# A change to a kernel

A Trainium2 kernel in raw Bass. Each change is traced through the code before it is run; then its result is given, and at the end why.

## The inputs

The reference program's inputs, by name, type and shape:

~~~text
x: float32 [3125, 64]
src: int32 [100000]
dst: int32 [100000]
edge_attr_64: float32 [100000, 64]
L0_gnn_Wq: float32 [64, 256]
L0_gnn_Wk: float32 [64, 256]
L0_gnn_Wv: float32 [64, 256]
L0_gnn_Wo: float32 [256, 64]
L0_gnn_gamma: float32 [64]
L0_gnn_beta: float32 [64]
L1_gnn_W0: float32 [3, 64, 64]
L1_gnn_b0: float32 [64]
L1_gnn_W1: float32 [3, 64, 64]
L1_gnn_b1: float32 [64]
L2_gnn_W1: float32 [64, 128]
L2_gnn_b1: float32 [128]
L2_gnn_ln_g: float32 [128]
L2_gnn_ln_b: float32 [128]
L2_gnn_W2: float32 [128, 64]
L2_gnn_b2: float32 [64]
L2_gnn_eps: float32 [1]
L3_gnn_fc_w: float32 [64, 64]
L3_gnn_attn_w: float32 [1, 128]
~~~

## The kernel

This version passes the check below. Parts that the changes do not touch are left out, as marked.

~~~python
from contextlib import ExitStack
import numpy as np
import concourse.bass as bass
import concourse.mybir as mybir
F32 = mybir.dt.float32
BF16 = mybir.dt.bfloat16
I32 = mybir.dt.int32
I16 = mybir.dt.int16
ALU = mybir.AluOpType
ACT = mybir.ActivationFunctionType
AX = mybir.AxisListType
P = 128
# ... lines 13 to 15 left out
H = 4
NB = -(-N // P)
# ... lines 18 to 20 left out
T = 8
GE = TP * T
G = E // GE
W = 40
SUB = 16
# ... lines 26 to 30 left out
Q = 4
# ... lines 32 to 81 left out
    def __init__(self, eng, sem, base=0):
        self.eng, self.sem, self.base, self.n = eng, sem, base, 0
# ... lines 84 to 92 left out
def over(ap, shape):
# ... lines 94 to 110 left out
def front(nc, I, S, sb, sem):
# ... lines 112 to 120 left out
    KQ = 4
# ... lines 122 to 127 left out
    X, tmp = (take(NB * D).rearrange(blocks, b=NB) for _ in range(2))
# ... lines 129 to 142 left out
    HT = take(KQ * P).rearrange("p (q c) -> p q c", q=KQ)
# ... lines 144 to 175 left out
    edges = sb("f_edges", [P, G, 5, T], F32)[:, :, :, :]
# ... lines 177 to 186 left out
    S.clears = 1 + NB
    upto = lambda b: LATE + b * (C2 - LATE) // NB
    with nc.Block() as block:
        @block.sync
        def _(sp):
            sp.dma_start(src.rearrange("p (c t) -> p c t", t=TC), I["src"].rearrange("(c p t) -> p c t", p=TP, t=TC)).then_inc(q["src"], 16)
            sp.wait_ge(q["pads"], 3)
            for raw, to, done in ((I["src"], srcT, q["srcT"]), (I["dst"], dstT, q["dstT"])):
                cut = (TB - 1) * P * TP
                sp.dma_start(to[:, 0:TB - 1, :], raw[0:cut].rearrange("(c r e) -> r c e", r=P, e=TP)).then_inc(done, 16)
                sp.dma_start(to[0:TL, TB - 1, :], raw[cut:E].rearrange("(r e) -> r e", e=TP)).then_inc(done, 16)
            sp.dma_start(X[:, 0:NB - 1, :], I["x"][0:(NB - 1) * P, :].rearrange("(b p) f -> p b f", p=P)).then_inc(q["x"], 16)
            sp.dma_start(X[0:LAST, NB - 1, :], I["x"][(NB - 1) * P:N, :]).then_inc(q["x"], 16)
            sp.dma_start(dg1[0:G, :], I["dst"].rearrange("(g e) -> g e", g=G)).then_inc(q["dgrp1"], 16)
            for k, w in enumerate((I["L0_gnn_Wq"], I["L0_gnn_Wk"], I["L0_gnn_Wv"])):
                sp.dma_start(Wt[0:D, k, :], w).then_inc(q["w"], 16)
            sp.dma_start(Wo[0:D, :, :], I["L0_gnn_Wo"].rearrange("(h c) o -> c h o", h=H)).then_inc(q["w"], 16)
            sp.dma_start(dst.rearrange("p (c t) -> p c t", t=TC), I["dst"].rearrange("(c p t) -> p c t", p=TP, t=TC)).then_inc(q["dst"], 16)
            sp.dma_start(dg[0:C2, :], I["dst"].rearrange("(g e) -> g e", g=C2)).then_inc(q["dgrp"], 16)
            sp.wait_ge(q["zero"], 1)
            sp.dma_start(S.zrow.unsqueeze(0), zrow[0:1, 0:ROW]).then_inc(q["stored"], 16)
            sp.dma_start(S.rt[:, :, 0:PAD], zrow[:, 0:H * PAD].rearrange("p (h n) -> p h n", h=H)).then_inc(q["stored"], 16)
            sp.wait_ge(q["pairs"], 1)
            sp.dma_start(S.pairs.rearrange("(c p t) k -> p c (t k)", p=TP, t=TC),
                         pairs.rearrange("p (c t) k -> p c (t k)", t=TC)).then_inc(q["stored"], 16)
            sp.wait_ge(q["stored"], 16 * STORES)
        @block.gpsimd
        def _(g):
# ... lines 215 to 253 left out
        def _(v):
# ... lines 255 to 347 left out
            def firsts():
# ... lines 349 to 352 left out
                v.tensor_copy(dB[0:C2, :], gm[0:C2, 6:7].to_broadcast([C2, P])).then_inc(q["nw"], 1)
            def items2():
# ... lines 355 to 371 left out
                v.sem_inc(q["items"], 1)
# ... lines 373 to 410 left out
            v.sem_inc(q["rows"], 1)
# ... lines 412 to 424 left out
        def _(act):
            def clear(c0, c1):
                act.dma_start(S.sorted[c0 * SLOTS:c1 * SLOTS, :].rearrange("(c p r) w -> p c (r w)", p=P, r=SLOTS // P),
                              zrow.unsqueeze(1).to_broadcast([P, c1 - c0, ZL])).then_inc(S.cleared, 16)
# ... lines 429 to 443 left out
            act.dma_start(S.h0.rearrange("(b p) f -> p b f", p=P), Hn).then_inc(q["stored"], 16)
# ... lines 445 to 447 left out
            act.wait_ge(q["edges"], 1)
            act.dma_start(S.edges.rearrange("p g k t -> p (g k t)"), edges[0:TP].rearrange("p g k t -> p (g k t)")).then_inc(q["stored"], 16)
            def kept(b0, b1):
                act.wait_ge(q["rt"], b1)
                for half in range(2):
                    for k in range(2):
                        act.dma_start(S.rt[half * D:(half + 1) * D, k:H:2, PAD + b0 * P:PAD + b1 * P],
                                      RT[k * D:(k + 1) * D, :, b0 * P:b1 * P]).then_inc(q["stored"], 16)
            for b in range(NB + 1):
                if b < NB:
# ... lines 458 to 460 left out
                    act.copy(HT[0:D, b % KQ, :], S.bank[2 + b % 2][0:D, 0:P]).then_inc(q["ht"], 1)
# ... lines 462 to 467 left out
                if b == 9:
                    act.wait_ge(q["items1"], 1)
                    act.dma_start(S.items.rearrange("(p c) k -> p (c k)", p=P), item1.rearrange("p c k -> p (c k)")).then_inc(q["stored"], 16)
                if b == 16:
                    kept(0, 15)
                if b == 22:
                    act.wait_ge(q["items"], 1)
                    act.dma_start(S.items2.rearrange("(p c) k -> p (c k)", p=P), item.rearrange("p c k -> p (c k)")).then_inc(q["stored"], 16)
            kept(15, NB)
            act.wait_ge(q["pos"], 1)
            act.dma_start(S.pos, pos_all).then_inc(q["stored"], 16)
        @block.tensor
        def _(pe):
# ... lines 481 to 558 left out
            pe.wait_ge(q["rows"], 1)
# ... lines 560 to 562 left out
def bring_half(nc, I, S, sp, c, hf):
    part = slice(hf * HALF, (hf + 1) * HALF)
    by_edge = "(p t) f -> p t f"
    sp.dma_start(S.load[0:TP, hf, :, 0:D], I["edge_attr_64"][bass.ds(c * CE, CE), :].rearrange(by_edge, t=TC)[:, part, :]
                 ).then_inc(S.landed[hf], 16)
    with nc.allow_non_contiguous_dma(reason="two node numbers behind each row of features"):
        sp.dma_start(S.load[0:TP, hf, :, D:D + 2], S.pairs[bass.ds(c * CE, CE), :].rearrange(by_edge, t=TC)[:, part, :]
                     ).then_inc(S.landed[hf], 16)
    sp.dma_start(S.to[:, hf, :], S.pos[:, bass.ds(c * TC + hf * HALF, HALF)]).then_inc(S.landed[hf], 16)
def attend(nc, I, S, sb, sem):
    HT = T // 2
    spot = sb("spot", [P, Q, 2], I32)
    rwin = sb("rwin", [P, 2, H, W], F32)
    hsrc = sb("hsrc", [P, Q, T, D], F32)
    hT = sb("hT", [P, HT, TP], F32)
    lo = sb("lo", [P, 2, T, P], BF16)
    hot = sb("hot", [P, T, SK], BF16)
    prod = sb("prod", [P, T, H, SUB], F32)
    at = sb("at", [P, T, SUB], BF16)
    AO = sb("AO", [P, T, H, SUB], F32)
    edges = sb("edges", [P, Q, 5, T], F32)
# ... lines 584 to 590 left out
    score, expo, attn = (small[0:TP, k, :] for k in range(2, 5))
    q = {n: sem("a_" + n) for n in (
        "rwin0", "rwin1", "zero", "spot_free",
        "lo", "squares", "lo_free", "hot", "hot_free", "turned", "moved", "scores", "scores_free", "soft", "expo", "ao", "ao_free", "carrier",
        "edges_free", "counted", "count_free", "u", "u_free", "zeros", "proj", "proj_free", "own")}
    spotted, landed = ([sem(f"a_{n}{s}") for s in range(Q)] for n in ("spot", "edges"))
    got = [[sem(f"a_got{s}{hf}") for hf in range(2)] for s in range(Q)]
    STEPS = 8
    half = NB * NP // 2
    third1, third2 = 32000, 64000
    SEEN = OFF[-1] + SUB
    FIRST = (0, next(t for t in range(T) if OFF[t] * NB + SK > HK))
    assert OFF[0] == 0 and all(OFF[t + 1] <= OFF[t] + SUB for t in range(T - 1)) and W // 2 < SEEN < W and OFF[FIRST[1]] <= W // 2
    assert T * H * SUB == 512 and 2 * D == P and Q % 2 == 0
    def scores_at(odd, r):
        return S.bank[r][0:TP, odd * HT * H * SUB:(odd + 1) * HT * H * SUB]
    def quads_of(eng):
        return eng.value_load(S.count[0:1, 1:2], min_val=1, max_val=P * IC // Q - 1)
    with nc.Block() as block:
        @block.sync
        def _(sp):
            n = quads_of(sp)
            def begin(i, s):
                g = sp.value_load(S.items[bass.ds(i, 1), 0:1], min_val=0, max_val=G - 1)
                sp.wait_ge(q["spot_free"], i + 1)
                sp.dma_start(spot[:, s, :], S.items[bass.ds(i, 1), :].to_broadcast([P, 2])).then_inc(spotted[s], 16)
                sp.wait_ge(q["lo"], i + 1)
                sp.wait_ge(q["edges_free"], i + 1)
                sp.dma_start(edges[0:TP, s, :, :], S.edges[:, bass.ds(g, 1)].rearrange("p g k t -> p (g k) t")).then_inc(landed[s], 16)
            with sp.Fori(0, n) as j:
                for s in range(Q):
                    begin(j * Q + s, s)
            begin(n * Q, 0)
            sp.wait_ge(S.cleared, 16 * S.clears)
            r = sp.value_load(S.ovn[0:1, 2:3], min_val=0, max_val=E)
            sp.dma_start(S.sorted[bass.ds(r + OVB, P), :], S.zrow[0:ROW].unsqueeze(0).to_broadcast([P, ROW])).then_inc(S.tail, 16)
            sp.wait_ge(S.padded, 1)
            for hf in range(2):
                bring_half(nc, I, S, sp, 0, hf)
        @block.gpsimd
        def _(g):
            g.memset(S.load[:, :, :, :], 0.0).then_inc(S.padded, 1)
            nc.clear_and_free_semaphores(S.before)
            g.memset(hsrc[:, Q - 1, :, :], 0.0).then_inc(q["zeros"], 1)
            g.memset(ones[:, :], 1.0).then_inc(q["zeros"], 1)
            g.memset(AO[:, :, :, :], 0.0).then_inc(q["zeros"], 1)
            g.memset(blank[:, :], 0.0).then_inc(q["zeros"], 1)
            g.memset(S.Apad[:, third2:2 * half].bitcast(F32), 0.0).then_inc(q["zero"], 1)
            with g.Fori(0, quads_of(g)) as j:
                for s in range(Q):
                    i = j * Q + s
                    g.wait_ge(landed[s], j * 16 + 16)
                    g.wait_ge(q["ao_free"], i + 1)
                    g.sem_inc(q["carrier"], 1)
                    for t in range(T):
                        g.indirect_dma_start(out=hsrc[:, s, t, :], out_offset=None, in_=S.h0[:, :],
                                             in_offset=bass.IndirectOffsetOnAxis(ap=edges.bitcast(I32)[:, s, 4, t:t + 1], axis=0)
                                             ).then_inc(got[s][t // HT], 16)
        @block.vector
        def _(v):
            v.sem_inc(q["spot_free"], Q)
            v.sem_inc(q["scores_free"], 4)
            v.sem_inc(q["proj_free"], 1)
            v.sem_inc(q["count_free"], 2)
            first = Own(v, q["own"])
            first.did(v.memset(edges[:, :, :, :], 0.0))
            first.step(v.memset(last[:, :], 0.0))
            v.sem_inc(q["edges_free"], Q)
            v.memset(S.hpw[:, :], 0.0).then_inc(q["zero"], 1)
            v.memset(S.Apad[:, 0:third1].bitcast(F32), 0.0).then_inc(q["zero"], 1)
            v.memset(S.Apad[:, 2 * half:2 * half + PAD], 0.0).then_inc(q["zero"], 1)
            v.wait_ge(q["zero"], 5)
            def place(own, s, seen):
                v.wait_ge(spotted[s], seen)
                v.wait_ge(landed[s], seen)
                own.step(v.tensor_scalar(near[0:TP, :, :], edges[0:TP, s, 0:2, :], spot[0:TP, s, 1:2], None, ALU.subtract))
                own.did(v.scalar_tensor_tensor(key, near[0:TP, 0, :], float(NB), edges[0:TP, s, 2, :], ALU.mult, ALU.add))
            place(first, 0, 16)
            with v.Fori(0, quads_of(v)) as j:
                for s in range(Q):
                    i, odd = j * Q + s, s % 2
                    pair = j * (Q // 2) + s // 2
                    own = Own(v, q["own"], j * (Q * STEPS + Q) + s * STEPS + 2 * (s // 2) + 4)
# ... lines 674 to 676 left out
                    def add_counts(k):
                        w = W // 2 if k == 0 else SEEN - W // 2
                        part = S.Apad[:, 0:NB * NP].rearrange("p (b n) -> p b n", b=NB)[:, :, bass.ds(b + k * (W // 2), w)]
                        seen = S.ps[:, 2048 + 512 * k:2048 + 512 * k + w * NB].rearrange("p (w b) -> p b w", b=NB)
                        v.tensor_tensor(part, part, seen, ALU.add).then_inc(q["count_free"], 1)
# ... lines 682 to 687 left out
                    own.step(v.tensor_tensor(at[0:TP, :, :], S.ramp[0:TP, 0:SUB].unsqueeze(1).to_broadcast([TP, T, SUB]),
                                             over(near[0:TP, 1, :], [TP, T, SUB]), ALU.is_equal))
                    v.wait_ge(q["scores"], i + 2)
                    for r in range(2):
                        v.tensor_tensor(prod[0:TP, r:T:2, :, :], scores_at(odd, r).rearrange("p (u h w) -> p u h w", u=HT, h=H),
                                        at[0:TP, r:T:2, :].unsqueeze(2).to_broadcast([TP, HT, H, SUB]), ALU.mult).then_inc(q["scores_free"], 1)
                    v.wait_ge(q["scores_free"], 2 * i + 6)
                    own.step(v.tensor_reduce(s4, prod[0:TP, :, :, :], AX.X, ALU.add))
                    own.step(v.tensor_reduce(top, s4, AX.X, ALU.max))
                    v.tensor_tensor(s4, s4, over(top, [TP, T, H]), ALU.subtract).then_inc(q["soft"], 1)
                    b = v.value_load(spot[0:1, s, 1:2], min_val=0, max_val=LASTB)
                    if odd == 0:
                        before, b0 = v.value_load(last[0:1, 0:1], min_val=0, max_val=LASTB), b
                    else:
                        own.step(v.tensor_copy(last[:, :], spot[0:1, s, 1:2]))
                    v.sem_inc(q["spot_free"], 1)
                    v.wait_ge(q["hot"], T * i + T)
                    v.sem_inc(q["edges_free"], 1)
                    place(own, (s + 1) % Q, j * 16 + 16 + 16 * ((s + 1) // Q))
                    v.wait_ge(q["expo"], i + 1)
                    own.step(v.tensor_reduce(top, e4, AX.X, ALU.add))
                    own.step(v.reciprocal(top, top))
                    own.step(v.tensor_tensor(a4, e4, over(top, [TP, T, H]), ALU.mult))
                    v.wait_ge(q["ao_free"], i + Q)
                    v.tensor_tensor(AO[0:TP, :, :, :], at[0:TP, :, :].unsqueeze(2).to_broadcast(four),
                                    a4.unsqueeze(3).to_broadcast(four), ALU.mult).then_inc(q["ao"], 1)
# ... lines 714 to 716 left out
                    if odd:
                        v.wait_ge(q["proj"], pair + 2)
                        own.step(v.tensor_tensor(S.hpw[:, bass.ds(before, SEEN)], S.hpw[:, bass.ds(before, SEEN)],
                                                 S.ps[0:D, 3584:3584 + SEEN], ALU.add))
                        v.tensor_tensor(S.hpw[:, bass.ds(b0, SEEN)], S.hpw[:, bass.ds(b0, SEEN)],
# ... lines 722 to 726 left out
            v.tensor_tensor(S.hpw[:, bass.ds(b, SEEN)], S.hpw[:, bass.ds(b, SEEN)], S.ps[0:D, 3584:3584 + SEEN], ALU.add)
        @block.scalar
        def _(act):
            act.sem_inc(q["u_free"], 1)
            act.sem_inc(q["moved"], 2)
            act.sem_inc(q["lo"], Q)
            act.wait_ge(q["zeros"], 4)
            def bring_sums(n, pair, s):
                act.wait_ge(q["u"], n + 1)
                act.wait_ge(q["proj"], pair + 1)
                act.copy(U[:, s, :].rearrange("d (h w) -> d h w", h=H)[:, :, 0:SEEN],
                         S.ps[0:D, 3072:3072 + H * W].rearrange("d (h w) -> d h w", h=H)[:, :, 0:SEEN]).then_inc(q["u_free"], 1)
            nc.scalar.activation(S.Apad[:, third1:third2].bitcast(F32), blank[:, 0:1].to_broadcast([P, (third2 - third1) // 2]), ACT.Copy
                                 ).then_inc(q["zero"], 1)
            def window(s, seen):
                act.wait_ge(spotted[s], seen)
                act.sem_inc(q["carrier"], 1)
                b = act.value_load(spot[0:1, s, 1:2], min_val=0, max_val=LASTB)
                act.dma_start(rwin[:, s % 2, :, :], S.rt[:, :, bass.ds(b, W)]).then_inc(q[f"rwin{s % 2}"], 16)
            def rows(n, s, seen):
                act.wait_ge(landed[s], seen)
                act.wait_ge(q["lo_free"], n + 1)
                for t in range(T):
                    op = nc.scalar.activation(lo[0:TP, s % 2, t, :], S.ramp[0:TP, 0:P], ACT.Square, bias=edges[0:TP, s, 3, t:t + 1])
                op.then_inc(q["squares"], 1)
                act.wait_ge(q["squares"], n + 1)
                nc.scalar.activation(lo[0:TP, s % 2, :, :], lo[0:TP, s % 2, :, :], ACT.Relu, bias=ones[0:TP, :], scale=-1.0).then_inc(q["lo"], 1)
            window(0, 16)
            rows(0, 0, 16)
            with act.Fori(0, quads_of(act)) as j:
                for s in range(Q):
                    i, odd = j * Q + s, s % 2
                    after, seen = (s + 1) % Q, j * 16 + 16 + 16 * ((s + 1) // Q)
                    act.wait_ge(q["turned"], i + 1)
                    act.wait_ge(q["scores"], i + 1)
                    act.copy(hT[:, :, :], S.bank[2 + odd][:, 0:HT * TP].rearrange("p (u e) -> p u e", u=HT)).then_inc(q["moved"], 1)
                    rows(i + 1, after, seen)
                    window(after, seen)
                    bring_sums(i, j * (Q // 2) + s // 2, odd)
                    act.wait_ge(q["soft"], i + 1)
                    nc.scalar.activation(expo, score, ACT.Exp).then_inc(q["expo"], 1)
            n = quads_of(act)
            act.wait_ge(q["rwin0"], n * (Q // 2 * 16) + 16)
            bring_sums(n * Q, n * (Q // 2), 0)
        @block.tensor
        def _(pe):
# ... lines 773 to 789 left out
            def project(pair, c):
# ... lines 791 to 795 left out
                    mm = pe.matmul(to, S.Mo[:, h * D:(h + 1) * D], U[:, 0:c, h * W:h * W + SEEN],
                                   start=(h == 0), stop=(h == H - 1))
                mm.then_inc(q["proj"], 1)
            def turn(n, s, j):
                pe.wait_ge(q["moved"], n + 1)
                for u in range(HT):
                    if u % 2 == 0:
                        pe.wait_ge(got[s][u // 2], j * (16 * HT) + 16 * HT)
                    mm = pe.transpose(S.bank[2 + s % 2][:, u * TP:(u + 1) * TP],
                                      hsrc[0:TP, s, 2 * u:2 * u + 2, :].rearrange("p t f -> p (t f)"), S.ident[0:TP, 0:TP])
                mm.then_inc(q["turned"], 1)
            n = quads_of(pe)
            with pe.Fori(0, n) as j:
                for s in range(Q):
# ... lines 810 to 816 left out
                    for t in range(T):
                        rows = slice(t % 2 * D, t % 2 * D + D)
                        mm = pe.matmul(scores_at(odd, t % 2)[:, t // 2 * H * SUB:(t // 2 + 1) * H * SUB], hT[rows, t // 2, :],
                                       rwin[rows, odd, :, OFF[t]:OFF[t] + SUB], start=True, stop=True, skip_group_check=True)
# ... lines 821 to 843 left out
def split3(nc, own, src, parts):
    v = nc.vector
    own.step(v.tensor_copy(parts[:, :, 0, :], src))
# ... lines 847 to 852 stand in the diff
    work = sb("w_work", [P, 6784], F32)
    view = lambda a, b: work[:, a:b]
    T0, T1, X = (view(k * NB * D, (k + 1) * NB * D).rearrange("p (b f) -> p b f", f=D) for k in range(3))
# ... lines 856 to 876 left out
    load, to = S.load, S.to
# ... lines 878 to 886 left out
    ohg = view(5792, 5792 + SP3 * D // 2).bitcast(BF16)
# ... lines 888 to 895 left out
    spot = view(6510, 6514).bitcast(I32).rearrange("p (s c) -> p s c", s=2)
# ... lines 897 to 906 left out
    omp = view(6340, 6340 + SP3 * D // 2).bitcast(BF16).rearrange("p (d f) -> p d f", d=SP3)
    pidx = S.R[:, 1114:1116]
# ... lines 909 to 915 stand in the diff
    qr = {n: sem("r_" + n) for n in ("sc00", "sc01", "sc10", "sc11", "ready", "carrier")}
    qm = {n: sem("m_" + n) for n in (
        "es0", "es1", "hw0", "hw1", "spot0", "spot1", "const", "consti", "own", "own2", "dl", "bc", "oht", "hg", "x", "hi", "rem", "low", "lo",
        "sc", "seeded", "oes", "oidx", "ohg", "ob", "ob_free", "omsg", "o_free")}
# ... lines 920 to 923 left out
    kept = [sem(f"t_kept{k}") for k in range(len(KEPT) - 1)]
    STAGE = (1, 4, 7)
    counts = S.A.rearrange("p (b k n) -> p b k n", b=NB, k=2)
    AFTER = 16
# ... lines 928 to 934 stand in the diff
        return S.A[:, r * NP + c * P:r * NP + (c + 1) * P]
    def pairs_of(eng):
        return eng.value_load(S.ovn[0:1, 6:7], min_val=1, max_val=-(-(C2 * MAXWIN2 + 1) // 2))
    def rest_of(eng):
        return eng.value_load(S.ovn[0:1, 1:2], min_val=1, max_val=-(-E // P))
    with nc.Block() as block:
        @block.sync
        def _(sp):
            sp.dma_start(T0, S.h0.rearrange("(b p) f -> p b f", p=P)).then_inc(q["h"], 16)
            def both(c):
                for hf in range(2):
                    for r in range(RUNS):
# ... lines 947 to 954 stand in the diff
            sp.dma_start(X[:, 0:NB - 1, :], I["x"][0:(NB - 1) * P, :].rearrange("(b p) f -> p b f", p=P)).then_inc(q["x"], 16)
            sp.dma_start(X[0:LAST, NB - 1, :], I["x"][(NB - 1) * P:N, :]).then_inc(q["x"], 16)
            sp.dma_start(gam[:, 0, :], I["L0_gnn_gamma"].unsqueeze(0).to_broadcast([P, D])).then_inc(q["gam"], 16)
            sp.dma_start(gam[:, 1, :], I["L0_gnn_beta"].unsqueeze(0).to_broadcast([P, D])).then_inc(q["gam"], 16)
            for k, (w, b) in enumerate(((I["L1_gnn_W0"], I["L1_gnn_b0"]), (I["L1_gnn_W1"], I["L1_gnn_b1"]))):
                sp.dma_start(Wc[:, k, :, :], w.rearrange("k i o -> i k o")).then_inc(qc["w"], 16)
                sp.dma_start(bias[:, k, :], b.unsqueeze(0).to_broadcast([P, D])).then_inc(qc["w"], 16)
            sp.dma_start(eps[:, :], I["L2_gnn_eps"].unsqueeze(0).to_broadcast([P, 1])).then_inc(q["gam"], 16)
            with sp.Fori(FEW, AFTER) as c:
                both(c)
            sp.wait_ge(q["turned"], 1)
            sp.dma_start(L.W1[0:D, :], I["L2_gnn_W1"]).then_inc(qc["tail"], 16)
            sp.dma_start(L.W1[D:D + 1, :], I["L2_gnn_b1"].unsqueeze(0)).then_inc(qc["tail"], 16)
            sp.dma_start(L.W2, I["L2_gnn_W2"]).then_inc(qc["tail"], 16)
            sp.dma_start(L.b2, I["L2_gnn_b2"].unsqueeze(0).to_broadcast([P, D])).then_inc(qc["tail"], 16)
            sp.dma_start(L.fc, I["L3_gnn_fc_w"]).then_inc(qc["tail"], 16)
            with nc.allow_non_contiguous_dma(reason="three columns of up to 128 values, once"):
                sp.dma_start(L.att, I["L3_gnn_attn_w"].rearrange("o (k c) -> c (o k)", k=2)).then_inc(qc["tail"], 16)
                sp.dma_start(L.g, I["L2_gnn_ln_g"].unsqueeze(1)).then_inc(qc["tail"], 16)
                sp.dma_start(L.b, I["L2_gnn_ln_b"].unsqueeze(1)).then_inc(qc["tail"], 16)
            with sp.Fori(AFTER, C2 - 1) as c:
                both(c)
            for hf in range(2):
# ... lines 978 to 991 stand in the diff
            g.iota(rampI, pattern=[[1, P]], base=1, channel_multiplier=0).then_inc(qm["consti"], 1)
            g.iota(hiI, pattern=[[P, NB]], base=0, channel_multiplier=0).then_inc(qm["consti"], 1)
            g.iota(pidxI, pattern=[[0, 1]], base=0, channel_multiplier=1).then_inc(qm["consti"], 1)
            g.wait_ge(S.tail, 16)
            with g.Fori(0, C2) as c:
                for hf in range(2):
                    g.wait_ge(S.landed[hf], c * 48 + 48)
                    g.sem_inc(qr["carrier"], 1)
                    for t in range(HALF):
                        g.indirect_dma_start(out=S.sorted, out_offset=bass.IndirectOffsetOnAxis(ap=to[:, hf, t:t + 1], axis=0),
                                             in_=load[:, hf, t, :], in_offset=None).then_inc(qr[f"sc{hf}{t // RUN}"], 16)
                        if t == HALF - 1:
                            g.wait_ge(qr[f"sc{hf}0"], c * (16 * RUN) + 16 * RUN)
                            g.sem_inc(qr["carrier"], 1)
                        elif t == RUN - 1 and hf == 1:
                            g.wait_ge(qr["sc01"], c * (16 * RUN) + 16 * RUN)
                            g.sem_inc(qr["carrier"], 1)
            g.wait_ge(qc["stored"], 48)
            with g.Fori(0, rest_of(g)) as k:
                g.wait_ge(qm["oes"], k * 16 + 16)
                g.sem_inc(qr["carrier"], 1)
                g.tensor_scalar(oidx[:, 0:1], oes[:, D + 1:D + 2], -1.0, 0.0, ALU.add, ALU.max).then_inc(qm["oidx"], 1)
                g.wait_ge(qm["oidx"], k + 1)
                g.sem_inc(qr["carrier"], 1)
                g.indirect_dma_start(out=ohg, out_offset=None, in_=S.h3.rearrange("n s f -> n (s f)"),
                                     in_offset=bass.IndirectOffsetOnAxis(ap=oidx[:, 0:1], axis=0)).then_inc(qm["ohg"], 16)
        @block.tensor
        def _(pe):
# ... lines 1020 to 1045 left out
            for n in range(7):
# ... lines 1047 to 1051 left out
                mm.then_inc(q["all"], 1)
            pe.wait_ge(q["one"], 7)
            for n in range(7):
                w = min(512, NP - 512 * n)
                if n == 6:
                    pe.wait_ge(q["rowc"], 1)
# ... lines 1058 to 1060 left out
                mm.then_inc(q["row"], 1)
            pe.wait_ge(q["rowc"], 7)
# ... lines 1063 to 1089 left out
            def block_of(k, i, m, linear):
# ... lines 1091 to 1102 left out
                mm.then_inc(p["prod"], 1)
# ... lines 1104 to 1181 left out
        def _(act):
            def keep(k):
                r0, r1 = KEPT[k], KEPT[k + 1]
                act.dma_start(S.counts[r0:r1].rearrange("b k p n -> p b k n"), counts[:, r0:r1]).then_inc(kept[k], 16)
            for k in range(3):
                keep(k)
            for n, (i, j, c) in enumerate(groups):
# ... lines 1189 to 1191 left out
                act.copy(S.A[:, i * NP + j * P:i * NP + (j + c) * P], S.bank[n % 3 * 2 + 1][:, 0:c * P]).then_inc(q["back_a"], 1)
            act.wait_ge(q["var"], 1)
            root(nc, st, NB).then_inc(q["root"], 1)
            act.wait_ge(q["store"], 1)
            act.dma_start(S.xs.rearrange("(p b) f -> p b f", p=P), X).then_inc(q["stored"], 16)
            act.wait_ge(q["var2"], 1)
            root(nc, st, NB).then_inc(q["root2"], 1)
            for n in range(7):
                w = min(512, NP - 512 * n)
                act.wait_ge(q["row"], n + 1)
                act.copy(S.hpT[0:1, 512 * n:512 * n + w], S.bank[n % 6][0:1, 0:w]).then_inc(q["rowc"], 1)
            act.wait_ge(q["rdeg"], 1)
            nc.scalar.activation(deg[:, 2, :], deg[:, 1, :], ACT.Sqrt).then_inc(q["rootd"], 1)
# ... lines 1205 to 1209 left out
            def scaled(b, n, m, bank):
                act.wait_ge(cl["y"], n + 1)
                nc.scalar.activation(turnedY[:, m, :], bank[:, 2 * D:3 * D], ACT.Copy, scale=dinv[:, 0, bass.ds(b, 1)]).then_inc(cl["t"], 1)
# ... lines 1213 to 1272 left out
            with act.Fori(0, n) as jj:
                for s in range(2):
                    i = jj * 2 + s
                    for g in range(GN):
# ... lines 1277 to 1281 left out
                        if g == 2:
                            first = base_of(i + 2)
                    bring(i + 2, s, chunk, first)
            for s in range(2):
                act.wait_ge(qm[f"spot{s}"], n * 16 + 16)
# ... lines 1287 to 1290 left out
        def _(v):
            own = Own(v, q["own"])
            v.memset(X[:, NB - 1, :], 0.0).then_inc(q["pads"], 1)
# ... lines 1294 to 1308 left out
            for n in range(7):
                v.wait_ge(q["all"], n + 1)
# ... lines 1311 to 1324 left out
            row = lambda k: gam[:, k, :].unsqueeze(1).to_broadcast(f3)
# ... lines 1326 to 1328 left out
            v.sem_inc(q["store"], 1)
            norm_steps(nc, own, X, T0, T1, st, D, True, turn_of(q, "var2", "root2"))
# ... lines 1331 to 1337 left out
            v.sem_inc(q["rdeg"], 1)
            own.step(v.tensor_scalar(deg[:, 0, :], deg[:, 0, :], 0.0, None, ALU.is_gt))
            v.wait_ge(q["rootd"], 1)
# ... lines 1341 to 1346 left out
            def block(t, b):
                return t[:, bass.ds(b * D, D)]
            def weighed(c, b, n, bank):
                v.wait_ge(cl["t"], n + 1)
                v.tensor_scalar(block(f1, b), bank[:, D:2 * D], dinv[:, 0, bass.ds(b, 1)], None, ALU.mult).then_inc(cl["y1"], 1)
                v.tensor_tensor(block(f0, b), bank[:, 0:D], bias[:, c, :], ALU.add).then_inc(cl["yfree"], 1)
                v.wait_ge(cl["y1"], n + 1)
            def remainder(k, b, src):
                v.wait_ge(cl["hi"], b + NB * k + 1)
                v.tensor_tensor(src, src, pieces[k % 2][:, bass.ds(b * (SP3 * D), D)], ALU.subtract).then_inc(cl["r"], 1)
            def lowest(k, b, src):
                v.wait_ge(cl["mid"], b + NB * k + 1)
                v.tensor_tensor(pieces[k % 2][:, bass.ds(b * (SP3 * D) + 2 * D, D)], src,
                                pieces[k % 2][:, bass.ds(b * (SP3 * D) + D, D)], ALU.subtract).then_inc(cl["lo"], 1)
            def summed(k, i, m, factor, target):
# ... lines 1362 to 1364 left out
                v.wait_ge(p["prod"], b + 1)
# ... lines 1366 to 1370 left out
            for b in range(NB):
# ... lines 1372 to 1375 left out
                if b == NB // 2:
                    v.sem_inc(props[0]["free"], UN)
            lowest(0, NB - 1, turnedY[:, (NB - 1) % UN, :])
            v.wait_ge(q["stored"], 16)
# ... lines 1380 to 1384 left out
            for k in range(4):
                if k == 1:
# ... lines 1387 to 1394 left out
                    v.sem_inc(props[2]["free"], UN)
                    linear(NB // UN, 0)
                else:
# ... lines 1398 to 1403 left out
                    if k != 3:
                        v.sem_inc(props[k + 1]["free"], UN)
            v.scalar_tensor_tensor(diag, S.ident[:, :], eps[:, :], S.ident[:, :], ALU.mult, ALU.add).then_inc(qc["h"], 1)
            v.wait_ge(qc["x"], 16)
            v.wait_ge(props[3]["sum"], NB)
# ... lines 1409 to 1415 left out
            v.wait_ge(qc["stored"], 48)
# ... lines 1417 to 1425 left out
            def begin(i, s, seen):
                mine = Own(v, qm["own"], i * STEPS)
                v.wait_ge(qm[f"spot{s}"], seen)
                v.wait_ge(qm[f"es{s}"], seen)
# ... lines 1430 to 1441 left out
            with v.Fori(0, pairs_of(v)) as jj:
                for s in range(2):
                    i = jj * 2 + s
                    for n in range(GN):
# ... lines 1446 to 1453 left out
                        v.tensor_tensor(lo[:, k, 0:m, :], ramp1b.unsqueeze(1).to_broadcast([P, m, P]),
                                        over(slo[:, s, cols], [P, m, P]), ALU.is_equal).then_inc(qm["lo"], 1)
# ... lines 1456 to 1459 left out
            v.wait_ge(qc["tail"], 128)
# ... lines 1461 to 1467 left out
            with v.Fori(0, rest_of(v)) as k:
# ... lines 1469 to 1471 left out
                def rows(n):
                    v.wait_ge(qm["ob_free"], k * GN + n + 1)
                    m = size(n)
                    v.tensor_tensor(lo[:, n % 2, 0:m, :], ramp1b.unsqueeze(1).to_broadcast([P, m, P]),
                                    over(oslo[:, cols_of(n)], [P, m, P]), ALU.is_equal).then_inc(qm["ob"], 1)
                rows(0)
                rows(1)
                v.wait_ge(qm["ohg"], k * 16 + 16)
# ... lines 1480 to 1492 left out
def mlp(nc, I, S, sem):
    L, X, Z = S.L, S.X, S.Z
    GB = 4
    STEPS = -(-NB // GB)
    W = GB * P
# ... lines 1498 to 1500 left out
    HT = S.R[0:D, W:2 * W]
# ... lines 1502 to 1506 left out
    run, seen = S.rows[:, 0, :], S.rows[:, 1, :].bitcast(BF16).rearrange("p (s n) -> p s n", s=2)
    turned, hidden, back, second, third, last = S.bank[0], (S.bank[1], S.bank[2]), S.bank[3], S.bank[4], S.bank[5], S.bank[6]
    q = {n: sem("l_" + n) for n in (
        "x", "own", "const", "u", "tp", "xt", "hid", "square", "root", "inv", "pre", "ztp", "zt", "sec", "free2", "centred",
        "square3", "root3", "inv3", "htp", "ht", "z", "zdone", "seen", "max", "fct", "wz")}
# ... lines 1512 to 1518 left out
        return bank[:, 0:size(g) * w].rearrange("p (b f) -> p b f", f=w)
# ... lines 1520 to 1526 stand in the diff
                if g >= 1:
# ... lines 1528 to 1533 left out
            def first(g):
# ... lines 1535 to 1541 left out
            def turn_hidden(g):
# ... lines 1543 to 1545 left out
                for n, b in enumerate(blocks(g)):
                    mm = pe.transpose(back[:, n * P:(n + 1) * P], pre[:, n, :], S.ident[:, :])
# ... lines 1548 to 1589 left out
        def _(act):
# ... lines 1591 to 1605 left out
            def hidden_back(g):
# ... lines 1607 to 1609 left out
                nc.scalar.activation(hidT[:, 0:size(g) * P], back[:, 0:size(g) * P], ACT.Relu, bias=L.b, scale=L.g).then_inc(q["zt"], 1)
# ... lines 1611 to 1619 left out
            def last_back(g):
                act.wait_ge(q["htp"], g + 1)
                if g >= 1:
# ... lines 1623 to 1631 stand in the diff
            squares(0)
            act.wait_ge(q["fct"], 1)
            act.copy(L.Wz[:, 0:D], back[0:D, 0:D]).then_inc(q["wz"], 1)
            act.copy(L.Wz[:, D:D + 2], hidden[1][0:D, 0:2]).then_inc(q["wz"], 1)
            for t in range(STEPS + 2):
                mine = list(blocks(t - 2)) if t >= 2 else []
# ... lines 1638 to 1649 left out
        @block.vector
        def _(v):
            own = Own(v, q["own"])
            def scaled(g):
# ... lines 1654 to 1658 left out
                v.tensor_tensor(pre[:, 0:size(g), :], of(hidden[g % 2], g, P), over(st[:, INV, cols(g)], [P, size(g), P]), ALU.mult
                                ).then_inc(q["pre"], 1)
            def centred(g):
# ... lines 1662 to 1668 left out
                v.tensor_tensor(U[:, cols(g), :], x3, over(st[:, MEAN, cols(g)], [P, size(g), D]), ALU.subtract).then_inc(q["centred"], 1)
# ... lines 1670 to 1677 left out
            def highest(b):
                v.wait_ge(q["seen"], b + 1)
                v.wait_ge(q["max"], b + 1)
                v.scalar_tensor_tensor(run, seen[:, b % 2, :], Z[:, b, D:D + 1], run, ALU.min, ALU.max).then_inc(q["max"], 1)
# ... lines 1682 to 1696 left out
def gat(nc, I, S, sb, sem, out):
    CUT = [0, 1024, 2048, NP]
    NC = len(CUT) - 1
    rows = S.rows
# ... lines 1701 to 1706 left out
    X, Z, A = S.X, S.Z, S.A
    GR = -(-NB // 4)
    q = {n: sem("g_" + n) for n in (
# ... lines 1710 to 1715 left out
    with nc.Block() as block:
        @block.scalar
        def _(act):
            for n in range(GR):
                act.wait_ge(q["row1"], n + 1)
                act.copy(r1[:, 512 * n:min(512 * n + 512, NP)], bank_of(n)).then_inc(q["got1"], 1)
            for b in range(NB):
                for k in range(NC):
                    act.wait_ge(q["y"], b * NC + k + 1)
                    part = wide[:, CUT[k]:CUT[k + 1]]
                    nc.scalar.activation(part, part, ACT.Exp, bias=sc[:, 1, b:b + 1]).then_inc(q["e"], 1)
            act.wait_ge(q["used"], NB * NC)
            for n in (0, 2, 4, 6):
                act.copy(oT[:, 512 * n:min(512 * n + 512, NP)], bank_of(n)[0:D + 1]).then_inc(q["moved_a"], 1)
        @block.tensor
        def _(pe):
            for n in range(GR):
                for c in range(4 * n, min(4 * n + 4, NB)):
                    mm = pe.transpose(S.bank[n][:, (c % 4) * P:(c % 4 + 1) * P], run[:, c * P:(c + 1) * P], S.ident[:, :])
                mm.then_inc(q["turned"], 1)
            pe.wait_ge(q["cols"], 1)
            for n in range(GR):
                for c in range(4 * n, min(4 * n + 4, NB)):
                    mm = pe.transpose(S.bank[n][:, (c % 4) * P:(c % 4 + 1) * P], c1[:, c:c + 1].to_broadcast([P, P]), S.ident[:, :])
                mm.then_inc(q["row1"], 1)
            for n in range(GR):
                if n >= 1:
                    pe.wait_ge(q["got1"], n)
                for c in range(4 * n, min(4 * n + 4, NB)):
                    mm = pe.transpose(S.bank[(n + 7) % 8][:, (c % 4) * P:(c % 4 + 1) * P], c2[:, c:c + 1].to_broadcast([P, P]), S.ident[:, :])
                mm.then_inc(q["row2"], 1)
            pe.wait_ge(q["got1"], GR)
            pe.wait_ge(q["got2"], GR)
            for b in range(NB):
                for k in range(NC):
                    pe.wait_ge(q["weigh"], b * NC + k + 1)
                    for c in range(CUT[k], CUT[k + 1], 512):
                        w = min(512, CUT[k + 1] - c)
                        mm = pe.matmul(S.ps[0:D + 1, c:c + w], Z[:, b, 0:D + 1], wide[:, c:c + w],
                                       start=(b == 0), stop=(b == NB - 1))
                    mm.then_inc(q["used"], 1)
            pe.wait_ge(q["moved_a"], 4)
            pe.wait_ge(q["moved_v"], 3)
            for n, (c0, c1_) in enumerate(outs):
                for c in range(c0, c1_):
                    mm = pe.transpose(S.bank[home[n]][:, (c - c0) * (D + 1):(c - c0 + 1) * (D + 1)], oT[:, c * P:(c + 1) * P],
                                      S.ident[0:D + 1, 0:D + 1])
                mm.then_inc(q["back"], 1)
        @block.vector
        def _(v):
# ... lines 1766 to 1806 left out
            for n, (a, z) in enumerate(outs):
                own = Own(v, q["own2"], n * 5)
                num = S.bank[home[n]][:, 0:(z - a) * (D + 1)].rearrange("p (c f) -> p c f", f=D + 1)
                v.wait_ge(q["back"], n + 1)
# ... lines 1811 to 1816 left out
        @block.sync
        def _(sp):
            for n, (a, z) in enumerate(outs):
                sp.wait_ge(q["done"], n + 1)
                if z < NB:
                    sp.dma_start(out[a * P:z * P, :].rearrange("(b p) f -> p b f", p=P), X[:, a:z, :]).then_inc(q["out"], 16)
                else:
                    sp.dma_start(out[a * P:(NB - 1) * P, :].rearrange("(b p) f -> p b f", p=P), X[:, a:NB - 1, :]).then_inc(q["out"], 16)
                    sp.dma_start(out[(NB - 1) * P:N, :], X[0:LAST, NB - 1, :]).then_inc(q["out"], 16)
            sp.wait_ge(q["out"], 16 * (len(outs) + 1))
def build(nc, I, out):
    with ExitStack() as ctx:
        def sb_in(stack):
            return lambda name, shape, dt: stack.enter_context(nc.sbuf_tensor(name, shape, dt))
        taken = []
        def sem(name):
            taken.append(nc.alloc_semaphore(name))
            return taken[-1]
# ... lines 1835 to 1837 left out
        S = Shared()
        S.Apad = keep("A", [P, PAD + NB * NP], BF16)
        S.A = S.Apad[:, PAD:PAD + NB * NP]
        S.ident = keep("ident", [P, P], F32)
# ... lines 1842 to 1848 stand in the diff
        S.items = dram("items", [P * IC, 2], I32)
        S.h0, S.xs, S.hs, S.x2 = (dram(n, [NP, D]) for n in ("h0", "x1", "h1", "x2"))
        S.edges = dram("edge_table", [TP, G, 5, T])
        S.rt = dram("rt", [2 * D, H, NPW])
        S.h3 = dram("h3", [NP3, SP3, D], BF16)
        S.items2 = dram("items2", [P * IC2, 2], I32)
        S.pairs = dram("edge_pairs", [E, 2])
        S.pos = dram("places", [P, C2 * TC], I32)
        S.sorted = dram("sorted_edges", [SORTED + SPARE, ROW])
        S.zrow = dram("zero_row", [ROW])
        S.counts = dram("counts", [NB, 2, P, NP // 2], BF16)
        with ExitStack() as graph:
# ... lines 1861 to 1867 left out
            with ExitStack() as layer0:
# ... lines 1869 to 1871 left out
                with ExitStack() as scratch:
                    front(nc, I, S, sb_in(scratch), sem)
                S.before = list(taken)
                taken.clear()
                with ExitStack() as scratch:
                    attend(nc, I, S, sb_in(scratch), sem)
                S.done = list(taken)
            with ExitStack() as scratch:
                spread(nc, I, S, sb_in(scratch), sem)
            loads.close()
            with ExitStack() as tail:
                S.X = sb_in(tail)("X", [P, NB, D], F32)
                S.Z = sb_in(tail)("Z", [P, NB, D + 2], F32)
                S.rows = sb_in(tail)("g_rows", [P, 2, NP], F32)
                mlp(nc, I, S, sem)
                with ExitStack() as scratch:
                    gat(nc, I, S, sb_in(scratch), sem, out)
# ... lines 1889 to 1906 left out
~~~

## The check

Each version is built for the chip and then run in the instruction-level simulator with its race detector on. The run must end, and the outputs must be finite and agree with the reference within bounds. A version can fail by a data race, a semaphore race, a deadlock, NaN or inf, wrong values, a read of memory that it has not written, or a refusal by the build. The simulator fills memory that was never written with NaN and refuses most reads of bytes that still belong to an earlier tile.

## Change 1, to the kernel above

~~~diff
--- before.py
+++ after.py
@@ -847,6 +847,11 @@
     own.step(v.tensor_tensor(src, src, parts[:, :, 0, :], ALU.subtract))
     own.step(v.tensor_copy(parts[:, :, 1, :], src))
     own.step(v.tensor_tensor(parts[:, :, 2, :], src, parts[:, :, 1, :], ALU.subtract))
+TAKE = 2
+AHEAD = 4
+def take_back(S, sp, r, rows):
+    counts = S.A.rearrange("p (b k n) -> p b k n", b=NB, k=2)
+    sp.dma_start(counts[:, r:r + rows], S.counts[r:r + rows].rearrange("b k p n -> p b k n")).then_inc(S.back, 16)
 def spread(nc, I, S, sb, sem):
     f3 = [P, NB, D]
     flat = "p b f -> p (b f)"
@@ -909,7 +914,7 @@
     pidxI = view(6675, 6676).bitcast(I32)
     q = {n: sem("t_" + n) for n in (
         "x", "h", "gam", "own", "pair", "back_v", "back_a", "hpt", "hpt_free", "one", "var", "root", "turned",
-        "rdeg", "rootd", "again", "store", "stored", "var2", "root2", "pads", "all", "row", "rowc")}
+        "rdeg", "rootd", "store", "stored", "var2", "root2", "pads", "all", "row", "rowc")}
     qc = {n: sem("c_" + n) for n in ("w", "ready", "var", "root", "x", "xdone", "hdone", "h", "tail", "stored", "zeros")}
     props = [{n: sem(f"c_{n}{k}") for n in ("prod", "free", "own", "sum") if (n, k) != ("sum", 1)} for k in range(4)]
     cl = {n: sem("k_" + n) for n in ("tp", "xt", "y", "t", "y1", "yfree", "hi", "r", "mid", "lo", "out", "wd")}
@@ -928,7 +933,6 @@
     FEW = 2
     RUN = HALF // 2
     RUNS = HALF // RUN
-    TAKE = 2
     ACC = 2048
     acc = S.ps[:, ACC:ACC + NB * D].rearrange("p (b f) -> p b f", f=D)
     def block_at(r, c):
@@ -947,8 +951,6 @@
                         sp.wait_ge(qr[f"sc{hf}{r}"], c * (16 * RUN) + 16 * RUN)
                     sp.sem_inc(qr["ready"], 1)
                     bring_half(nc, I, S, sp, c + 1, hf)
-            def again(r):
-                sp.dma_start(counts[:, bass.ds(r, TAKE)], S.counts[bass.ds(r, TAKE)].rearrange("b k p n -> p b k n")).then_inc(q["again"], 16)
             for c in range(FEW):
                 both(c)
             sp.wait_ge(q["pads"], 1)
@@ -978,14 +980,14 @@
                 for r in range(RUNS):
                     sp.wait_ge(qr[f"sc{hf}{r}"], C2 * 16 * RUN)
                 sp.sem_inc(qr["ready"], 1)
-            sp.wait_ge(props[3]["prod"], NB)
-            with sp.Fori(0, NB // TAKE) as c:
-                again(c * TAKE)
-            sp.dma_start(counts[:, NB - 1], S.counts[NB - 1].rearrange("k p n -> p k n")).then_inc(q["again"], 16)
-            with sp.Fori(0, rest_of(sp)) as k:
+            rest = rest_of(sp)
+            with sp.Fori(0, rest) as k:
                 sp.wait_ge(qm["o_free"], k + 1)
                 sp.dma_start(oes, S.sorted[bass.ds(k * P + OVB, P), :]).then_inc(qm["oes"], 16)
-            sp.wait_ge(q["again"], 16 * (NB // TAKE + 1))
+            sp.wait_ge(qm["ohg"], rest * 16)
+            sp.wait_ge(props[3]["prod"], NB)
+            for r in range(AHEAD):
+                take_back(S, sp, r * TAKE, TAKE)
         @block.gpsimd
         def _(g):
             nc.clear_and_free_semaphores(S.done)
@@ -1520,7 +1522,8 @@
     with nc.Block() as block:
         @block.sync
         def _(sp):
-            sp.dma_start(X[:, :, :], S.x2.rearrange("(p b) f -> p b f", p=P)).then_inc(q["x"], 16)
+            for r in range(AHEAD * TAKE, NB, TAKE):
+                take_back(S, sp, r, min(TAKE, NB - r))
         @block.tensor
         def _(pe):
             def turn(g):
@@ -1623,9 +1626,12 @@
                     act.wait_ge(q["z"], g)
                 nc.scalar.activation(HT[:, 0:size(g) * P], third[0:D, 0:size(g) * P], ACT.Relu).then_inc(q["ht"], 1)
             def see(b):
+                if b % TAKE == 0:
+                    act.wait_ge(S.back, 16 * (b // TAKE + 1))
                 if b >= 2:
                     act.wait_ge(q["max"], b)
                 nc.scalar.activation(seen[:, b % 2, :], S.A[:, b * NP:(b + 1) * NP], ACT.Copy, bias=-BIG / 2, scale=BIG).then_inc(q["seen"], 1)
+            act.dma_start(X[:, :, :], S.x2.rearrange("(p b) f -> p b f", p=P)).then_inc(q["x"], 16)
             act.copy(U[:, 16:NB, :], acc[:, 16:NB, :]).then_inc(q["u"], 1)
             act.wait_ge(q["const"], 2)
             bring(0)
@@ -1842,7 +1848,7 @@
         S.identb = keep("identb", [P, P], BF16)
         S.count = keep("count", [1, 3], I32)
         S.ovn = keep("ovn", [1, 8], I32)
-        S.cleared, S.tail, S.padded = (nc.alloc_semaphore(n) for n in ("cleared", "tail", "padded"))
+        S.cleared, S.tail, S.padded, S.back = (nc.alloc_semaphore(n) for n in ("cleared", "tail", "padded", "back"))
         S.landed = [nc.alloc_semaphore(f"landed{hf}") for hf in range(2)]
         S.ps = ctx.enter_context(nc.psum_tensor("ps", [P, 4096], F32))
         S.bank = [S.ps[:, 512 * k:512 * (k + 1)] for k in range(8)]
~~~

### Trace

1. The diff, hunk by hunk.
- Hunk 1 adds `TAKE = 2`, `AHEAD = 4` and `take_back`, a sync-queue DMA from `S.counts` into `S.A` that adds 16 to `S.back`.
- Hunk 2 drops the semaphore `again` from `q`.
- Hunk 3 drops the local `TAKE`.
- Hunk 4 drops the helper `again(r)`.
- Hunk 5 reorders the end of spread's sync program. The `oes` loop comes first, then waits on `qm["ohg"]` and `props[3]["prod"]`, then four `take_back` calls. The final wait on all copies goes.
- Hunk 6 puts the remaining `take_back` calls on mlp's sync queue in place of the `X` load.
- Hunk 7 adds a wait on `S.back` in `see(b)` and issues the `X` load from the scalar engine.
- Hunk 8 allocates `S.back`.

2. Names first. `take_back` uses `S.A`, `S.counts`, `S.back` and the module's `NB`, all of which exist before spread is called. `S.back` comes from `nc.alloc_semaphore`, not from `sem`, so it is not in `taken` and `nc.clear_and_free_semaphores(S.done)` does not touch it. One semaphore goes and one comes, though the new one lives longer. No printed line clears `S.back`, so it begins at its allocated value and only rises.

3. Shapes. `N` is defined on an omitted line. `for n in range(7)` over `NP` in steps of 512 bounds `NB` to 25..28, and the old separate copy of row `NB - 1` after `NB // TAKE` pairs means `NB` is odd. Take 25 as the example, so `NP` is 3200.
- `counts` is [128, 25, 2, 1600], and `counts[:, r:r + 2]` matches `S.counts[r:r + 2]` rearranged to p b k n.
- Spread takes r = 0, 2, 4, 6, which is rows 0 to 7.
- mlp takes r = 8, 10, ..., 24, and the last has `min(2, 25 - 24)` = 1 row.
- That is 13 copies and 208 in all. Every row is covered once, both sides are bf16, and nothing goes out of bounds.

4. May the first copies overwrite `S.A` while something still reads it? The propagation matmuls read `S.A` through `block_at`. The line `sp.wait_ge(props[3]["prod"], NB)` still stands in front of the first `take_back`, as it did in front of the old copies. The stores into `S.counts` are issued by `keep` on the scalar queue with one semaphore each, `kept[k]`. Their waits are in omitted lines, and the diff does not alter them.

5. Can the new order in hunk 5 hang? The old loop `rest_of(sp)` waited on `o_free`, which the vector loop supplies. Neither the printed gather loop nor the printed vector loop waits on `again` or on the restored counts, so running the `oes` loop first takes nothing from them. For each k, gpsimd waits `oes` >= 16k + 16, computes `oidx`, and the gather adds 16 to `ohg`. After `rest` trips `ohg` reaches 16 * rest, which is exactly what `sp.wait_ge(qm["ohg"], rest * 16)` asks for. It is a total, so it can be met and it means all have landed. There is no cycle here.

6. The `X` load moved to the scalar engine. A DMA from ACT is HWDGE, which the Trainium skill allows for a plain copy. `S.x2` was filled in spread under waits that stand in omitted lines. The consumer still uses `q["x"]`, with one increment of 16 from one DMA, so that value is sound. `X` lives in memory allocated after `loads.close()`. The pending `take_back` copies write only `S.A`, which `keep` holds for the whole kernel, so no freed slot is involved.

7. Now the count that `see` relies on. The wait is `if b % TAKE == 0: act.wait_ge(S.back, 16 * (b // TAKE + 1))`, followed by a read of `S.A[:, b * NP:(b + 1) * NP]`.
- b = 0 waits for 16 and reads row 0; b = 1 has no wait and reads row 1.
- b = 8 waits for 80, meaning copy 4, the first one of mlp.
- b = 24 waits for 208, which is all 13 copies.
The last wait is a total and cannot be met early. What do the twelve earlier ones establish?

8. Which copies can be in flight together? Spread issues four in a row with no wait between them, and its sync program ends after `take_back(S, sp, r * TAKE, TAKE)`. The wait that closed the old version, `sp.wait_ge(q["again"], 16 * (NB // TAKE + 1))`, is gone. mlp issues nine more, again with no wait between them. All of them increment the one semaphore `S.back`.

9. Does the shared queue order their completions? The Trainium skill, on its DMA page, says completion is not FIFO per issuing engine. Each of up to 16 engines adds 1 when its own share lands, and with two DMAs in flight on one semaphore, a wait for 16·(k+1) can pass before DMA k has fully landed. For b = 0, engines 0 to 14 may have finished copy 0 and one of them copy 1 as well, which gives 15 + 1 = 16 while engine 15's partitions of row 0 still hold old data. The wait for 16 is then met by an increment of copy 1. The same holds at 32, 48 and up to 192.

10. Does anything else order them? If the block boundary were known to drain outstanding DMAs, copies 0 to 3 would be complete and `S.back` would stand at 64 when mlp begins, making the waits of b = 0, 2, 4, 6 sound. No printed line shows such a drain. Even then, b = 8 waits for 80 while copies 4 to 12 are all in flight on mlp's sync queue. Nothing separates them, so the wait for 80 can be filled by shares of copies 5 and 6. The suspicion stands whichever way the boundary works.

11. How does the printed passing code wait on partly complete streams? Slots get their own semaphores: `spotted[s]`, `landed[s]`, `rwin0`/`rwin1`, `kept[k]`. Groups such as `got` and `S.landed` are waited for at the full total of what may be in flight. The removed `again` was also waited for only at its total. The new wait is the first printed one that takes partial values from several copies in flight.

12. Remaining places. Does `see` run in rising b, so that the threshold never falls? `mine = list(blocks(t - 2))` follows rising groups, so it does. The following kernel part, gat, reads `A` after mlp, where the scalar engine has waited for 208, so that part is covered. No operand is illegal for its engine.

13. Weighing. The order of copies against matmuls, the shapes and the final total all hold. The fault is the twelve partial waits on `S.back`, which increments of different DMAs can meet. The unordered reads of `S.A` that follow are the same fault seen as a data race, so that is the second candidate; stale counts would be a consequence. The forecast is a semaphore race reported at the wait in `see`.

Verdict before the run: it fails with a semaphore race (chance of passing: 12 in 100).

### Result

The version failed with a semaphore race.

~~~text
SemaphoreRace: Activation (I-11914) waits for semaphore $103 back >= 16, which can be met by SP (I-3746) (incremented it to 16) and also by SP (I-11612) (incremented it to 208): on hardware the wait may pass after either.
~~~

## Trying a fix

Steps 8 to 10 found this. `Activation` is `see(0)`'s wait for `back >= 16`; SP's I-3746, to 16, is likely copy 0, and I-11612, to 208, copy 12. The repair must order each copy behind the previous increments. A wait inside `take_back` covers both callers without another semaphore.

~~~diff
--- before.py
+++ after.py
@@ -852,4 +852,6 @@
 def take_back(S, sp, r, rows):
     counts = S.A.rearrange("p (b k n) -> p b k n", b=NB, k=2)
+    if r:
+        sp.wait_ge(S.back, 16 * (r // TAKE))
     sp.dma_start(counts[:, r:r + rows], S.counts[r:r + rows].rearrange("b k p n -> p b k n")).then_inc(S.back, 16)
 def spread(nc, I, S, sb, sem):
~~~

Copy n starts only after all 16n increments before it, so an increment that `see` did not count is ordered after those it did, and its rows have landed. Starts at r = 0, 2, 4 and onward give thresholds 16 to 192, each reachable, and the last copy makes 208. Only DMA completion feeds the waits, so no cycle arises. The copies lose their overlap with one another. The moved `X` load or an omitted reader of `S.A` might still show a hidden fault. Chance of passing: 86 in 100.

The patched version passed the check.

The run confirms that the patched version passes; it was not run on a chip. The patch cures the fault but adds more order than needed: `see` needs only its own rows landed, while all 13 copies now run one at a time. The repair did not have to order the copies, as the text before the run says: a semaphore for each copy, with `see` waiting for 16 on the one of its rows, would also remove the rival increments. Spread's SP program waits for copies 0 to 2 before issuing copy 3, so at most one copy is outstanding when that program ends, where the change allowed four.

## Why change 1 failed

The deciding rule is on the DMA page of the Trainium skill: DMAs on one queue are not ordered in completion, each engine adds its own 1, and with two DMAs in flight on one semaphore an intermediate multiple of 16 does not show that the earlier one landed. Before the change, SP waited on `q["again"]` only for the total of all copies, at the end of its spread program.

A chip is exposed too: the same page reports stale partitions observed on trn2 from this pattern, so `see` could read old bytes of `S.A` (not run).

The trace in hindsight. Step 9 decided it, with step 8 showing that nothing separates the copies. The counts of steps 3 and 7 hold.

Step 5 rests partly on left-out lines: the increments of `o_free` are not printed in the vector loop. Step 4 names left-out waits itself.

The result bears on the doubt of step 10: the first wait itself is reported, with an increment to 208 as a rival. If that increment is mlp's last copy, as is likely, the checker credits no drain of SP's outstanding copies at the block boundary. The data race named second in step 13 has the same root. The patched version shows none: each copy now starts after the increments of the earlier ones, so the partial counts stand for landed rows.

To carry over. When one final wait for a stream of DMAs is replaced by a wait per piece, check that each piece in flight has its own semaphore, or that each piece is issued only after the earlier ones have landed; on a shared one, where nothing orders the pieces so, only the total of all DMAs that may be in flight shows that data has landed.
